# A change to a kernel

A Trainium2 kernel in raw Bass. Each change is traced through the code before it is run; then its result is given, and at the end why.

## The inputs

From the reference program:

~~~python
kernel_name = 'mk_prb_d1_jaxref_r8_3fcf5b'
~~~

The reference program's inputs, by name, type and shape:

~~~text
L0_attn_x: float32 [2, 512, 512]
L0_attn_Wq: float32 [4096, 512]
L0_attn_Wk: float32 [1024, 512]
L0_attn_Wv: float32 [1024, 512]
L0_attn_Wo: float32 [512, 4096]
L0_ffn_router_w: float32 [512, 16]
L0_ffn_router_b: float32 [16]
L0_ffn_router_bias: float32 [16]
L0_ffn_ew1: float32 [16, 512, 128]
L0_ffn_eb1: float32 [16, 128]
L0_ffn_ew2: float32 [16, 512, 128]
L0_ffn_eb2: float32 [16, 128]
L0_ffn_ew3: float32 [16, 128, 512]
L0_ffn_eb3: float32 [16, 512]
L0_ffn_sw1: float32 [512, 256]
L0_ffn_sb1: float32 [256]
L0_ffn_sw2: float32 [512, 256]
L0_ffn_sb2: float32 [256]
L0_ffn_sw3: float32 [256, 512]
L0_ffn_sb3: float32 [512]
~~~

## The kernel

This version passes the check below. Parts that the changes do not touch are left out, as marked.

~~~python
from contextlib import ExitStack
import numpy as np
import concourse.bass as bass
from concourse import mybir
F32 = mybir.dt.float32
F32R = mybir.dt.float32r
BF16 = mybir.dt.bfloat16
ALU = mybir.AluOpType
ACT = mybir.ActivationFunctionType
AX_X = mybir.AxisListType.X
P = 128
B, T, D = 2, 512, 512
TB = T // P
NB = B * TB
HC = D // P
HEADS, KV = 32, 8
G = HEADS // KV
E, GROUPS, TOPG, TOPK = 16, 4, 2, 2
EG = E // GROUPS
SLOTS = E + 2
PAIRS = SLOTS // 2
EPS = 1e-5
BIG = 3.0e38
MASKED = -1.0e38
TR_BANKS, ROUTE_BANK, GATE_BANKS = (5, 6), 7, (4, 5)
LT_BANKS = (3, 4)
UP_BANKS, LIN_BANKS, DOWN_BANKS = (0, 1), (2, 3), (4, 5, 6, 7)
B3_BANKS = UP_BANKS + LIN_BANKS
S_BANKS, PROJ_BANK, OUT_BANK, PT_BANKS, OT_BANK = (0, 1, 2), 3, 4, (5, 6), 7
FIRST_Q_BANKS, FIRST_KV_BANKS, FIRST_KT_BANK = (3, 0, 1, 2), (4, 5), 6
SHARE = [((0, 1), (2, 3)), ((0, 1), (2, 3)), ((0,), (1,), (2,), (3,)), ((0,), (1,), (2,), (3,))]
HALVES = [((0,), (1,)), ((0,), (1,)), ((0, 1), (2, 3)), ((0, 1), (2, 3))]
USES = 12
USE0 = [0, 2, 4, 8]
TRS = 10
TR0 = [0, 1, 3, 6]
Q_SLOT, Q_ORDER = (4, 0, 1, 3), (1, 2, 4, 6)
K_SLOT, K_ORDER, V_SLOT, V_ORDER = 2, 3, 4, 5
def wait_count(eng, sem, value):
    if not isinstance(value, int) or value > 0:
        eng.wait_ge(sem, value)
def count(per_step, g, b, k):
    return (2 * per_step) * g + (per_step * b + k)
def block_before(g, b, i, n=1):
    i -= n
    return (g, b, i) if i >= 0 else (g, 0, i + TB) if b else (g - 1, 1, i + TB)
def build(nc, x, wq, wk, wv, wo, experts, eb3, router_w, router_b, router_bias,
          q_cos, q_sin, k_rot, out):
    gate_rows = nc.dram_tensor("gate_rows", (E, B * T), F32).ap()
    xt = x.rearrange("(n p) d -> n p d", p=P)
    ot = out.rearrange("(n p) d -> n p d", p=P)
    with ExitStack() as ctx:
        def sb(name, shape, dt=F32, stack=ctx):
            return stack.enter_context(nc.sbuf_tensor(name, shape, dt))
        def sem(name):
            return ctx.enter_context(nc.semaphore(name))
# ... lines 57 to 62 left out
        bank = [ctx.enter_context(nc.psum_tensor(f"bank{i}", [P, 512], F32)) for i in range(8)]
        raw = sb("raw", [P, 5, D])
# ... lines 65 to 86 left out
        before = sb("before", [P, E, E], stack=early)
# ... lines 88 to 102 left out
        qc = sb("qc", [P, T])
        qs = sb("qs", [P, T])
        kr = sb("kr", [P, TB, 3, 64])
        wo_hi = sb("wo_hi", [P, G, D], F32R)
        wo_lo = sb("wo_lo", [P, G, D], F32R)
# ... lines 108 to 113 left out
        rot = sb("rot", [P, 3, T])
# ... lines 115 to 142 left out
        raw_in = [sem(f"raw_in{s}") for s in range(5)]
        w_hi_ok, w_split, wo_hi_ok, wo_split = sem("w_hi_ok"), sem("w_split"), sem("wo_hi_ok"), sem("wo_split")
# ... lines 145 to 149 left out
        oT_hi_ok, oT_split, o_psum, o_added = (sem(n) for n in ("oT_hi_ok", "oT_split", "o_psum", "o_added"))
# ... lines 151 to 153 left out
        EXPERTS_DONE = NB
        @block.sync
        def _(sp):
            def load(slot, src):
                sp.dma_start(raw[:, slot, :], src).then_inc(raw_in[slot], 16)
            for n in range(NB):
                sp.dma_start(y[:, n, :], xt[n]).then_inc(x_in[n], 16)
# ... lines 161 to 184 left out
            sp.wait_ge(b3_added, EXPERTS_DONE)
            sp.dma_start(qc[:, :], q_cos).then_inc(tables_in, 16)
            sp.dma_start(qs[:, :], q_sin).then_inc(tables_in, 16)
            sp.dma_start(kr[:, :, :, :], k_rot).then_inc(tables_in, 16)
            def key_head(g, more):
                def row(t, n):
                    return t[bass.ds(n, 1), :, :].rearrange("a p n -> (a p) n")
                for c, order in enumerate((Q_ORDER[1], Q_ORDER[2], K_ORDER, Q_ORDER[3])):
                    sp.wait_ge(w_split, 6 * g + order)
                    load(c, row(wo, G * g + c))
                if more:
                    sp.wait_ge(w_split, 6 * g + V_ORDER)
                    load(Q_SLOT[0], row(wq, G * g + G))
                    sp.wait_ge(wo_split, 4 * g + 1)
                    load(Q_SLOT[1], row(wq, G * g + (G + 1)))
                    sp.wait_ge(wo_split, 4 * g + 3)
                    load(Q_SLOT[2], row(wq, G * g + (G + 2)))
                    load(K_SLOT, row(wk, g + 1))
                    sp.wait_ge(wo_split, 4 * g + 4)
                    load(Q_SLOT[3], row(wq, G * g + (G + 3)))
                    sp.wait_ge(w_split, 6 * g + (6 + Q_ORDER[0]))
                    load(V_SLOT, row(wv, g + 1))
# ... lines 207 to 214 left out
        def _(pool):
# ... lines 216 to 228 left out
            def split(hi, lo, src, hi_ok, lo_ok, n):
                nc.gpsimd.tensor_scalar(hi, src, 1.0, 1.0, ALU.mult, ALU.mult).then_inc(hi_ok, 1)
                pool.wait_ge(hi_ok, n)
                nc.gpsimd.tensor_tensor(lo, src, hi.bitcast(F32), ALU.subtract).then_inc(lo_ok, 1)
            def expert_weights(q):
                for s in range(2):
# ... lines 235 to 251 left out
            def add_q(g, b, h):
                pool.wait_ge(q_turned, count(4, g, b, h + 1))
                wait_count(pool, q_split, count(4, g, b, h))
                nc.gpsimd.tensor_tensor(rot[:, 2, :], rot[:, 0, :], rot[:, 1, :], ALU.add).then_inc(q_summed, 1)
            def add_k(g, b, i):
                pool.wait_ge(k_turned, count(2, g, b, i + 1))
                nc.gpsimd.tensor_tensor(ksum[:, 2 * i:2 * i + 2, :], krot[:, 0], krot[:, 1], ALU.add)\
                    .then_inc(k_summed, 1)
            def split_q(g, h, used):
                wait_count(pool, q_psum, used)
                pool.wait_ge(raw_in[Q_SLOT[h]], 32 * g + 16)
                pool.sem_inc(pool_free, 1)
                split(wq_hi[:, h, :], wq_lo[:, h, :], raw[:, Q_SLOT[h], :], w_hi_ok, w_split, 6 * g + Q_ORDER[h])
            def split_kv(g, kv, used):
                slot, order = ((K_SLOT, K_ORDER), (V_SLOT, V_ORDER))[kv]
                wait_count(pool, kv_psum, used)
                pool.wait_ge(raw_in[slot], 32 * g + (16, 32)[kv])
                pool.sem_inc(pool_free, 1)
                src = raw[:, slot, :].rearrange("p (c o) -> p c o", c=HC)
                split(wkv_hi[:, :, kv, :], wkv_lo[:, :, kv, :], src, w_hi_ok, w_split, 6 * g + order)
            def normalise(g, b, i):
                pool.wait_ge(rsum_ok, count(4, g, b, i + 1))
                pool.sem_inc(pool_free, 1)
                for h in range(G):
                    row = prob[:, i % 2, h, 0:P * (i + 1)]
                    last = nc.gpsimd.tensor_scalar(row, row, rsum[:, G * i + h:G * i + h + 1], 1.0, ALU.mult, ALU.mult)
                last.then_inc(prob_ok, 1)
# ... lines 279 to 318 left out
        def _(act):
            act.wait_ge(var_ready, 1)
            nc.scalar.activation(lnt[:, 1, :], lnt[:, 0, :], ACT.Sqrt).then_inc(std_ready, 1)
            for n in range(B * HC):
                c, b = n % HC, n // HC
                act.wait_ge(xT_psum, n + 1)
                nc.scalar.activation(xT_hi[:, c, b * T:(b + 1) * T], bank[TR_BANKS[n % 2]][:, :], ACT.Copy)\
                    .then_inc(xT_hi_ok, 1)
            act.wait_ge(lT_psum, 1)
            for j in range(B):
                last = nc.scalar.activation(lT[:, j * T:(j + 1) * T], bank[LT_BANKS[j]][0:E, :], ACT.Copy)
            last.then_inc(lT_copied, 1)
            act.wait_ge(shifted_ok, 1)
            nc.scalar.activation(score, score, ACT.Exp).then_inc(exp_ok, 1)
            def gates_in_rows():
                act.wait_ge(gT_psum, 1)
                for j in range(2):
                    last = nc.scalar.activation(gT[:, j * T:(j + 1) * T], bank[GATE_BANKS[j]][:, :], ACT.Copy)
                last.then_inc(gT_copied, 1)
            def pair(q):
                for t in range(4):
                    s, b = t % 2, t // 2
                    act.wait_ge(up_psum, 4 * q + (t + 1))
                    wait_count(act, h_ok, 4 * q + (t - 1))
                    nc.scalar.activation(act_out[:, t % 2, :], bank[UP_BANKS[t % 2]][:, :], ACT.Silu,
                                         bias=ebias[:, s, 0:1]).then_inc(silu_ok, 1)
                    act.wait_ge(h_ok, 4 * q + (t + 1))
                    nc.scalar.activation(h_hi[:, s, b, :], hid[:, t % 2, :], ACT.Copy).then_inc(h_hi_ok, 1)
            pair(0)
            gates_in_rows()
            with act.Fori(1, PAIRS) as q:
                pair(q)
            act.wait_ge(b3_added, EXPERTS_DONE)
            def hi_q(g, b, h):
                act.wait_ge(q_summed, count(4, g, b, h + 1))
                nc.scalar.activation(q_hi[:, b, h, :], rot[:, 2, :], ACT.Copy).then_inc(q_hi_ok, 1)
            def hi_v(g, b, i, at=PROJ_BANK):
                act.wait_ge(k_turned, count(2, g, b, i + 1))
                if i == 0:
                    wait_count(act, pv_done, count(TRS, g, b, TR0[TB - 1] + 2 - 2 * TRS))
                src = bank[at].rearrange("p (n k o) -> p n k o", n=2, k=2)[:, :, 1, :]
                nc.scalar.activation(v_hi[:, b, 2 * i:2 * i + 2, :], src, ACT.Copy).then_inc(v_hi_ok, 1)
            def hi_kT(g, b, at=PROJ_BANK):
                act.wait_ge(kT_psum, count(1, g, b, 1))
                nc.scalar.activation(kT_hi[:, b, :], bank[at][:, :], ACT.Copy).then_inc(kT_hi_ok, 1)
            def exps(g, b, i, m):
                use = USE0[i] + m
                act.wait_ge(max_ok, count(USES, g, b, use + 1))
                for k, h in enumerate(SHARE[i][m]):
                    col = slice(G * i + h, G * i + h + 1)
                    last = nc.scalar.activation(prob[:, i % 2, h, 0:P * (i + 1)],
                                                bank[S_BANKS[use % 3]][:, 256 * k:256 * k + P * (i + 1)], ACT.Exp,
                                                bias=nmax[:, col], accum_out=psum_row[:, col])
                last.then_inc(exps_ok, 1)
            def hi_oT(pg, pb, pi):
                act.wait_ge(pv_done, count(TRS, pg, pb, TR0[pi] + pi + 1))
                wait_count(act, o_psum, count(4, pg, pb, pi - 1))
                nc.scalar.activation(oT_hi[:, pi % 2], bank[OT_BANK].rearrange("p (h t) -> p h t", h=G), ACT.Copy)\
                    .then_inc(oT_hi_ok, 1)
            def hi_pT(g, b, n):
                act.wait_ge(pT_psum, count(TRS, g, b, n + 1))
                wait_count(act, pv_done, count(TRS, g, b, n - 1))
                nc.scalar.activation(pT_hi[:, n % 2, :], bank[PT_BANKS[n % 2]][:, :], ACT.Copy).then_inc(pT_hi_ok, 1)
            hi_v(0, 0, 0, FIRST_KV_BANKS[0])
            hi_q(0, 0, 0)
            hi_v(0, 0, 1, FIRST_KV_BANKS[1])
            hi_q(0, 0, 1)
            hi_kT(0, 0, FIRST_KT_BANK)
            hi_q(0, 0, 2)
            hi_q(0, 0, 3)
            def slot(g, b, i, more, begun):
                following = (g, 1) if b == 0 else (g + 1, 0)
                feeds = more or b == 0
                last = block_before(g, b, i)
                values = [last[:2] + (TR0[last[2]] + j,) for j in range(last[2] + 1)] if begun else []
                if i == 0 and begun:
                    hi_q(g, b, TB - 1)
                for part in HALVES[i][0]:
                    exps(g, b, i, part)
                for v in values[:2]:
                    hi_pT(*v)
                for part in HALVES[i][1]:
                    exps(g, b, i, part)
                if feeds and i:
                    hi_q(*following, i - 1)
                for v in values[2:]:
                    hi_pT(*v)
                if feeds and i < 2:
                    hi_v(*following, i)
                if feeds and i == 2:
                    hi_kT(*following)
                if begun:
                    hi_oT(*last)
                if b == 0 and i == 1:
                    wait_count(act, o_psum, 8 * g)
                    for c in range(G):
                        act.wait_ge(raw_in[c], 32 * g + 32)
                        nc.scalar.activation(wo_hi[:, c, :], raw[:, c, :], ACT.Copy).then_inc(wo_hi_ok, 1)
            def key_head(g, more, first=False):
                for n in range(B * TB):
                    slot(g, n // TB, n % TB, more, n > 0 or not first)
            key_head(0, True, first=True)
            with act.Fori(1, KV - 1) as g:
                key_head(g, True)
            key_head(KV - 1, False)
            for j in range(TB):
                hi_pT(KV - 1, 1, TR0[TB - 1] + j)
            hi_oT(KV - 1, 1, TB - 1)
        @block.vector
        def _(dve):
            done = [0]
            def link(ins):
                done[0] += 1
                ins.then_inc(chain, 1)
                dve.wait_ge(chain, done[0])
# ... lines 434 to 443 left out
            var, std, inv, tmp = (lnt[:, k, :] for k in range(4))
            nc.vector.tensor_scalar(var, mv[:, :, 1], EPS, None, ALU.add).then_inc(var_ready, 1)
            dve.wait_ge(std_ready, 1)
            link(nc.vector.reciprocal(inv, std))
            link(nc.vector.tensor_tensor(tmp, inv, inv, ALU.mult))
            link(nc.vector.tensor_tensor(tmp, tmp, var, ALU.mult))
            link(nc.vector.tensor_scalar(tmp, tmp, -0.5, 1.5, ALU.mult, ALU.add))
            link(nc.vector.tensor_tensor(inv, inv, tmp, ALU.mult))
            for n in range(NB):
                nc.vector.tensor_scalar(xn[:, n, :], y[:, n, :], mv[:, n, 0:1], inv[:, n:n + 1],
                                        ALU.subtract, ALU.mult).then_inc(xn_ready, 1)
            dve.wait_ge(small_in, 64)
            link(nc.vector.tensor_copy(rw_hi[:, :, :], rw[:, :, :]))
            nc.vector.tensor_tensor(rw_lo[:, :, :], rw[:, :, :], rw_hi[:, :, :].bitcast(F32), ALU.subtract)\
                .then_inc(rw_ok, 1)
            link(nc.vector.tensor_copy(b3_hi[:, :], b3[:, :]))
            link(nc.vector.tensor_tensor(b3_lo[:, :], b3[:, :], b3_hi[:, :].bitcast(F32), ALU.subtract))
            for n in range(B * HC):
# ... lines 462 to 464 left out
                nc.vector.tensor_tensor(xT_lo[:, c, span], bank[TR_BANKS[n % 2]][:, :], xT_hi[:, c, span].bitcast(F32),
                                        ALU.subtract).then_inc(xT_ok, 1)
            def hidden(q, t):
                s, b = t % 2, t // 2
# ... lines 469 to 475 left out
                nc.vector.scalar_tensor_tensor(h, bank[LIN_BANKS[t % 2]][:, :], ebias[:, s, 1:2],
                                               gate[:, s, b * T:(b + 1) * T], ALU.add, ALU.mult).then_inc(lin_ok, 1)
                dve.wait_ge(lin_ok, 4 * q + (t + 1))
                dve.wait_ge(silu_ok, 4 * q + (t + 1))
                nc.vector.tensor_tensor(h, h, act_out[:, t % 2, :], ALU.mult).then_inc(h_ok, 1)
                dve.wait_ge(h_hi_ok, 4 * q + (t + 1))
                nc.vector.tensor_tensor(h_lo[:, s, b, :], h, h_hi[:, s, b, :].bitcast(F32), ALU.subtract)\
                    .then_inc(h_split, 1)
            def over_blocks(row):
                return row.unsqueeze(1).broadcast_to([P, NB, E])
            def over_experts(col):
                return col.unsqueeze(2).broadcast_to([P, NB, E])
# ... lines 488 to 490 left out
            link(nc.vector.tensor_reduce(red[:, 0, :], score, AX_X, ALU.max))
            nc.vector.tensor_tensor(score, score, over_experts(red[:, 0, :]), ALU.subtract).then_inc(shifted_ok, 1)
            dve.wait_ge(exp_ok, 1)
            link(nc.vector.tensor_reduce(red[:, 1, :], score, AX_X, ALU.add))
            link(nc.vector.reciprocal(red[:, 2, :], red[:, 1, :]))
            link(nc.vector.tensor_tensor(score, score, over_experts(red[:, 2, :]), ALU.mult))
            link(nc.vector.tensor_tensor(score, score, over_blocks(rb[:, 1, :]), ALU.add))
            def top(result, v, n, k, between=lambda t: None):
                v_i = v.unsqueeze(3).broadcast_to([P, NB, n, n])
                v_j = v.unsqueeze(2).broadcast_to([P, NB, n, n])
                more, same = beat[:, 0, :, 0:n, 0:n], beat[:, 1, :, 0:n, 0:n]
                link(nc.vector.tensor_tensor(more, v_j, v_i, ALU.is_gt))
                link(nc.vector.tensor_tensor(same, v_j, v_i, ALU.is_equal))
                between(1)
                link(nc.vector.tensor_tensor(same, same, before[:, 0:n, 0:n].unsqueeze(1).broadcast_to([P, NB, n, n]),
                                             ALU.mult))
                link(nc.vector.tensor_tensor(more, more, same, ALU.add))
                between(2)
                link(nc.vector.tensor_reduce(result, more, AX_X, ALU.add))
                link(nc.vector.tensor_scalar(result, result, float(k), None, ALU.is_lt))
            dve.wait_ge(consts, 8)
            in_groups = score.rearrange("p n (g e) -> p n g e", g=GROUPS)
            link(nc.vector.tensor_reduce(grp[:, 0], in_groups, AX_X, ALU.max))
            top(grp[:, 1], grp[:, 0], GROUPS, TOPG)
            link(nc.vector.tensor_scalar(grp[:, 2], grp[:, 1], -1.0, BIG, ALU.add, ALU.mult))
            masked_groups = masked.rearrange("p n (g e) -> p n g e", g=GROUPS)
            link(nc.vector.tensor_tensor(masked_groups, in_groups,
                                         grp[:, 1].unsqueeze(3).broadcast_to([P, NB, GROUPS, EG]), ALU.mult))
            link(nc.vector.tensor_tensor(masked_groups, masked_groups,
                                         grp[:, 2].unsqueeze(3).broadcast_to([P, NB, GROUPS, EG]), ALU.add))
            hidden(0, 0)
            top(chosen, masked, E, TOPK, between=lambda t: hidden(0, t))
            nc.vector.tensor_tensor(gates[:, :, 0:E], score, chosen, ALU.mult).then_inc(gates_ok, 1)
            def add_down(q, b):
                for k in range(TB):
                    n = TB * b + k
                    dve.wait_ge(down_psum, 8 * q + (n + 1))
                    nc.vector.tensor_tensor(y[:, n, :], y[:, n, :], bank[DOWN_BANKS[n % 4]][:, :], ALU.add)\
                        .then_inc(down_added, 1)
            hidden(0, 3)
            add_down(0, 0)
            with dve.Fori(1, PAIRS) as q:
                hidden(q, 0)
                hidden(q, 1)
                add_down(q - 1, 1)
                hidden(q, 2)
                hidden(q, 3)
                add_down(q, 0)
            link(nc.vector.tensor_copy(gT_hi[:, :], gT[:, :]))
            nc.vector.tensor_tensor(gT_lo[:, :], gT[:, :], gT_hi[:, :].bitcast(F32), ALU.subtract).then_inc(gT_ok, 1)
            add_down(PAIRS - 1, 1)
            for n in range(NB):
                dve.wait_ge(b3_psum, n + 1)
                nc.vector.tensor_tensor(y[:, n, :], y[:, n, :], bank[B3_BANKS[n % 4]][:, :], ALU.add)\
                    .then_inc(b3_added, 1)
            dve.wait_ge(tables_in, 48)
            def turn_q(g, b, h, at=PROJ_BANK, between=lambda: None):
                q = bank[at]
                dve.wait_ge(q_psum, count(4, g, b, h + 1))
                wait_count(dve, q_summed, count(4, g, b, h))
                nc.vector.tensor_tensor(rot[:, 0, :], q[:, :], qc[:, :], ALU.mult)
                between()
                nc.vector.tensor_tensor(rot[0:64, 1, :], q[64:128, :], qs[64:128, :], ALU.mult)
                nc.vector.tensor_tensor(rot[64:128, 1, :], q[0:64, :], qs[0:64, :], ALU.mult).then_inc(q_turned, 1)
            def lo_q(g, b, h):
                dve.wait_ge(q_hi_ok, count(4, g, b, h + 1))
                nc.vector.tensor_tensor(q_lo[:, b, h, :], rot[:, 2, :], q_hi[:, b, h, :].bitcast(F32), ALU.subtract)\
                    .then_inc(q_split, 1)
            def turn_k(g, b, i, at=PROJ_BANK):
                k = bank[at].rearrange("p (n k f o) -> p n k f o", n=2, k=2, f=2)[:, :, 0]
                table = kr[:, 2 * i:2 * i + 2]
                one, two = (krot[:, m].rearrange("p n (f o) -> p n f o", f=2) for m in range(2))
                dve.wait_ge(kv_psum, count(2, g, b, i + 1))
                wait_count(dve, k_summed, count(2, g, b, i))
                nc.vector.tensor_tensor(one, k, table[:, :, 0:1, :].broadcast_to([P, 2, 2, 64]), ALU.mult)
                nc.vector.tensor_tensor(two[:, :, 0, :], k[:, :, 1, :], table[:, :, 1, :], ALU.mult)
                nc.vector.tensor_tensor(two[:, :, 1, :], k[:, :, 0, :], table[:, :, 2, :], ALU.mult)\
                    .then_inc(k_turned, 1)
            def lo_v(g, b, i, at=PROJ_BANK):
                src = bank[at].rearrange("p (n k o) -> p n k o", n=2, k=2)[:, :, 1, :]
                dve.wait_ge(v_hi_ok, count(2, g, b, i + 1))
                nc.vector.tensor_tensor(v_lo[:, b, 2 * i:2 * i + 2, :], src, v_hi[:, b, 2 * i:2 * i + 2, :].bitcast(F32),
                                        ALU.subtract).then_inc(v_split, 1)
            def lo_kT(g, b, at=PROJ_BANK):
                dve.wait_ge(kT_hi_ok, count(1, g, b, 1))
                nc.vector.tensor_tensor(kT_lo[:, b, :], bank[at][:, :], kT_hi[:, b, :].bitcast(F32),
                                        ALU.subtract).then_inc(kT_split, 1)
            def maxima(g, b, i, m):
                heads = SHARE[i][m]
                use, k = USE0[i] + m, len(heads)
                s = bank[S_BANKS[use % 3]][:, :].rearrange("p (k s) -> p k s", k=k)[:, :, 0:P * (i + 1)]
                dve.wait_ge(s_psum, count(USES, g, b, use + 1))
                col = G * i + heads[0]
                nc.vector.tensor_reduce(nmax[:, col:col + k], s, AX_X, ALU.max, negate=True).then_inc(max_ok, 1)
            def inverse_sums(g, b, i):
                dve.wait_ge(exps_ok, count(USES, g, b, USE0[i] + len(SHARE[i])))
                nc.vector.reciprocal(rsum[:, G * i:G * i + G], psum_row[:, G * i:G * i + G]).then_inc(rsum_ok, 1)
            def lo_oT(pg, pb, pi):
                dve.wait_ge(oT_hi_ok, count(4, pg, pb, pi + 1))
                nc.vector.tensor_tensor(oT_lo[:, pi % 2], bank[OT_BANK].rearrange("p (h t) -> p h t", h=G),
                                        oT_hi[:, pi % 2].bitcast(F32), ALU.subtract).then_inc(oT_split, 1)
            def add_out(pg, pb, pi):
                dve.wait_ge(o_psum, count(4, pg, pb, pi + 1))
                n = TB * pb + pi
                nc.vector.tensor_tensor(y[:, n, :], y[:, n, :], bank[OUT_BANK][:, :], ALU.add).then_inc(o_added, 1)
            def lo_pT(g, b, n):
                dve.wait_ge(pT_hi_ok, count(TRS, g, b, n + 1))
                nc.vector.tensor_tensor(pT_lo[:, n % 2, :], bank[PT_BANKS[n % 2]][:, :],
                                        pT_hi[:, n % 2, :].bitcast(F32), ALU.subtract).then_inc(pT_split, 1)
            turn_k(0, 0, 0, FIRST_KV_BANKS[0])
            turn_q(0, 0, 0, FIRST_Q_BANKS[0])
            lo_v(0, 0, 0, FIRST_KV_BANKS[0])
            turn_k(0, 0, 1, FIRST_KV_BANKS[1])
            lo_q(0, 0, 0)
            turn_q(0, 0, 1, FIRST_Q_BANKS[1])
            lo_v(0, 0, 1, FIRST_KV_BANKS[1])
            lo_q(0, 0, 1)
            turn_q(0, 0, 2, FIRST_Q_BANKS[2])
            lo_kT(0, 0, FIRST_KT_BANK)
            lo_q(0, 0, 2)
            turn_q(0, 0, 3, FIRST_Q_BANKS[3])
            lo_q(0, 0, 3)
            def slot(g, b, i, more, begun, begun2):
                following = (g, 1) if b == 0 else (g + 1, 0)
                feeds = more or b == 0
                last = block_before(g, b, i)
                values = [last[:2] + (TR0[last[2]] + j,) for j in range(last[2] + 1)] if begun else []
                ahead = list(HALVES[i][0])
                if feeds and i:
                    if i == 1:
                        turn_q(*following, i - 1)
                    else:
                        turn_q(*following, i - 1, between=lambda: maxima(g, b, i, ahead.pop(0)))
                if i == 0 and begun:
                    lo_q(g, b, TB - 1)
                for part in ahead:
                    maxima(g, b, i, part)
                for v in values[:2]:
                    lo_pT(*v)
                for part in HALVES[i][1]:
                    maxima(g, b, i, part)
                if feeds and i:
                    lo_q(*following, i - 1)
                for v in values[2:3]:
                    lo_pT(*v)
                if feeds and i < 2:
                    turn_k(*following, i)
                for v in values[3:]:
                    lo_pT(*v)
                inverse_sums(g, b, i)
                if feeds and i < 2:
                    lo_v(*following, i)
                if feeds and i == 2:
                    lo_kT(*following)
                if begun:
                    lo_oT(*last)
                if feeds and i == 3:
                    turn_q(*following, i)
                if begun2:
                    add_out(*block_before(g, b, i, 2))
                if b == 0 and i == 1:
                    for c in range(G):
                        dve.wait_ge(wo_hi_ok, 4 * g + (c + 1))
                        nc.vector.tensor_tensor(wo_lo[:, c, :], raw[:, c, :], wo_hi[:, c, :].bitcast(F32),
                                                ALU.subtract).then_inc(wo_split, 1)
            def key_head(g, more, first=False):
                for n in range(B * TB):
                    slot(g, n // TB, n % TB, more, n > 0 or not first, n > 1 or not first)
            key_head(0, True, first=True)
            with dve.Fori(1, KV - 1) as g:
                key_head(g, True)
            key_head(KV - 1, False)
            for j in range(TB):
                lo_pT(KV - 1, 1, TR0[TB - 1] + j)
            add_out(KV - 1, 1, TB - 2)
            lo_oT(KV - 1, 1, TB - 1)
            add_out(KV - 1, 1, TB - 1)
        @block.tensor
        def _(pe):
            def product(dst, terms, stop=True):
                for k, (a_hi, a_lo, c_hi, c_lo) in enumerate(terms):
                    nc.tensor.matmul(dst, a_lo, c_hi, start=k == 0, stop=False)
                    nc.tensor.matmul(dst, a_hi, c_lo, start=False, stop=False)
                    last = nc.tensor.matmul(dst, a_hi, c_hi, start=False, stop=stop and k == len(terms) - 1)
                return last
            pe.wait_ge(consts, 8)
# ... lines 677 to 692 left out
            def logits_by_token():
                pe.wait_ge(lT_copied, 1)
                for n in range(NB):
                    last = nc.tensor.transpose(bank[ROUTE_BANK][:, n * E:(n + 1) * E], lT[:, n * P:(n + 1) * P],
                                               ident[0:E, 0:E])
                last.then_inc(logits_ok, 1)
            def gates_in_rows():
                pe.wait_ge(gates_ok, 1)
                for n in range(NB):
                    last = nc.tensor.transpose(bank[GATE_BANKS[n // TB]][:, n % TB * P:(n % TB + 1) * P],
                                               gates[:, n, :], ident[:, :])
                last.then_inc(gT_psum, 1)
            def output_biases():
                pe.wait_ge(gT_ok, 1)
                pe.wait_ge(silu_ok, 4 * PAIRS)
                pe.wait_ge(lin_ok, 4 * PAIRS)
                for n in range(NB):
                    cols = slice(n * P, (n + 1) * P)
                    wait_count(pe, b3_added, n - 3)
                    product(bank[B3_BANKS[n % 4]][:, :],
                            [(gT_hi[:, cols], gT_lo[:, cols], b3_hi[:, :], b3_lo[:, :])]).then_inc(b3_psum, 1)
            def up(q, t):
                s, b = t % 2, t // 2
                span = slice(b * T, (b + 1) * T)
                if b == 0:
                    pe.wait_ge(ew_split, 6 * q + (2 + 2 * s))
                wait_count(pe, silu_ok, 4 * q + (t - 1))
                wait_count(pe, lin_ok, 4 * q + (t - 1))
                for m, banks in enumerate((UP_BANKS, LIN_BANKS)):
                    last = product(bank[banks[t % 2]][:, :],
                                   [(ew_hi[:, s, m, c * P:(c + 1) * P], ew_lo[:, s, m, c * P:(c + 1) * P],
                                     xT_hi[:, c, span], xT_lo[:, c, span]) for c in range(HC)])
                last.then_inc(up_psum, 1)
            def down(q, b):
                pe.wait_ge(h_split, 4 * q + (2 * b + 2))
                if b == 0:
                    pe.wait_ge(ew_split, 6 * q + 6)
                for k in range(TB):
                    n = TB * b + k
                    wait_count(pe, down_added, 8 * q + (n - 3))
                    cols = slice(k * P, (k + 1) * P)
                    product(bank[DOWN_BANKS[n % 4]][:, :],
                            [(h_hi[:, s, b, cols], h_lo[:, s, b, cols], ew_hi[:, s, 2, :], ew_lo[:, s, 2, :])
                             for s in range(2)]).then_inc(down_psum, 1)
# ... lines 737 to 753 left out
            output_biases()
            def project_q(g, b, h, c, weights, at=None):
                span = slice(b * T, (b + 1) * T)
                if c == 0 and weights:
# ... lines 758 to 769 left out
                if c == HC - 1:
                    last.then_inc(q_psum, 1)
            def project_kv(g, b, i, k, weights, at=None):
                if weights and k == 0:
                    pe.wait_ge(w_split, 6 * g + V_ORDER)
                if at is None and k == 0:
                    pe.wait_ge(q_turned, count(4, g, b, i))
                n = TB * b + 2 * i + k
                cols = slice(n * P, (n + 1) * P)
                last = product(bank[PROJ_BANK if at is None else at][:, k * 2 * P:(k + 1) * 2 * P],
                               [(xT_hi[:, c, cols], xT_lo[:, c, cols],
                                 wkv_hi[:, c].rearrange("p k o -> p (k o)"),
                                 wkv_lo[:, c].rearrange("p k o -> p (k o)")) for c in range(HC)])
                if k == 1:
                    last.then_inc(kv_psum, 1)
            def transpose_k(g, b, at=None):
                if at is None:
                    pe.wait_ge(q_turned, count(4, g, b, 2))
                pe.wait_ge(k_summed, count(2, g, b, 2))
                for k in range(TB):
                    last = nc.tensor.transpose(bank[PROJ_BANK if at is None else at][:, k * P:(k + 1) * P], ksum[:, k, :], ident[:, :])
                last.then_inc(kT_psum, 1)
            def scores(g, b, i, half):
                if i == 0:
                    pe.wait_ge(kT_split, count(1, g, b, 1))
                    pe.wait_ge(q_split, count(4, g, b, (2, 4)[half]))
                width = max(256, P * (i + 1))
                cols = slice(i * P, (i + 1) * P)
                for m in HALVES[i][half]:
                    use = USE0[i] + m
                    wait_count(pe, exps_ok, count(USES, g, b, use - 2))
                    for k, h in enumerate(SHARE[i][m]):
                        s = bank[S_BANKS[use % 3]]
                        product(s[:, 256 * k:256 * k + width],
                                [(q_hi[:, b, h, cols], q_lo[:, b, h, cols], kT_hi[:, b, 0:width], kT_lo[:, b, 0:width])],
                                stop=False)
                        diagonal = 256 * k + P * i
                        last = nc.tensor.matmul(s[:, diagonal:diagonal + P], ident16[:, :], causal[:, :],
                                                start=False, stop=True)
                    last.then_inc(s_psum, 1)
            def transpose_p(g, b, i, j):
                n = TR0[i] + j
                if j == 0:
                    pe.wait_ge(prob_ok, count(4, g, b, i + 1))
                wait_count(pe, pT_split, count(TRS, g, b, n - 1))
                for h in range(G):
                    last = nc.tensor.transpose(bank[PT_BANKS[n % 2]][:, h * P:(h + 1) * P],
                                               prob[:, i % 2, h, j * P:(j + 1) * P], ident[:, :])
                last.then_inc(pT_psum, 1)
            def values(g, b, i, j):
                n = TR0[i] + j
                pe.wait_ge(pT_split, count(TRS, g, b, n + 1))
                if j == 0:
                    wait_count(pe, oT_split, count(4, g, b, i))
                a_hi, a_lo, c_hi, c_lo = v_hi[:, b, j, :], v_lo[:, b, j, :], pT_hi[:, n % 2, :], pT_lo[:, n % 2, :]
                nc.tensor.matmul(bank[OT_BANK][:, :], a_lo, c_hi, start=j == 0, stop=False)
                nc.tensor.matmul(bank[OT_BANK][:, :], a_hi, c_lo, start=False, stop=False)
                nc.tensor.matmul(bank[OT_BANK][:, :], a_hi, c_hi, start=False, stop=j == i).then_inc(pv_done, 1)
            def project_out(pg, pb, pi, h, wo_of=None):
                if h == 0:
                    if wo_of is not None:
                        pe.wait_ge(wo_split, 4 * wo_of + 4)
                    pe.wait_ge(oT_split, count(4, pg, pb, pi + 1))
                    wait_count(pe, o_added, count(4, pg, pb, pi))
                dst, k = bank[OUT_BANK][:, :], pi % 2
                nc.tensor.matmul(dst, oT_lo[:, k, h], wo_hi[:, h, :], start=h == 0, stop=False)
                nc.tensor.matmul(dst, oT_hi[:, k, h], wo_lo[:, h, :], start=False, stop=False)
                last = nc.tensor.matmul(dst, oT_hi[:, k, h], wo_hi[:, h, :], start=False, stop=h == G - 1)
                if h == G - 1:
                    last.then_inc(o_psum, 1)
            pe.wait_ge(b3_added, EXPERTS_DONE)
            project_kv(0, 0, 0, 0, True, FIRST_KV_BANKS[0])
            project_kv(0, 0, 0, 1, True, FIRST_KV_BANKS[0])
            for h in range(G):
                if h == 1:
                    project_kv(0, 0, 1, 0, True, FIRST_KV_BANKS[1])
                    project_kv(0, 0, 1, 1, True, FIRST_KV_BANKS[1])
                for c in range(HC):
                    project_q(0, 0, h, c, True, FIRST_Q_BANKS[h])
                if h == 2:
                    transpose_k(0, 0, FIRST_KT_BANK)
            def slot(g, b, i, more, begun, begun2):
                ng, nb = (g, 1) if b == 0 else (g + 1, 0)
                last, last2 = block_before(g, b, i), block_before(g, b, i, 2)
                steps_q, steps_kv, steps_out = [], [], []
                if more or b == 0:
                    steps_q = [lambda c=c: project_q(ng, nb, i, c, b == 1) for c in range(HC)]
                    if i < 2:
                        steps_kv = [lambda k=k: project_kv(ng, nb, i, k, b == 1) for k in range(2)]
                    elif i == 2:
                        steps_kv = [lambda: transpose_k(ng, nb)]
                if begun2:
                    wo_of = g if b == 0 and i == 2 else None
                    steps_out = [lambda h=h: project_out(*last2, h, wo_of) for h in range(G)]
                fill = steps_q + steps_out if i == TB - 1 else steps_kv + steps_out + steps_q
                scores(g, b, i, 0)
                n = last[2] + 1 if begun else 0
                for j in range(min(2, n)):
                    transpose_p(*last, j)
                scores(g, b, i, 1)
                for j in range(n):
                    if fill:
                        fill.pop(0)()
                    values(*last, j)
                    if j + 2 < n:
                        transpose_p(*last, j + 2)
                for work in fill:
                    work()
            def key_head(g, more, first=False):
                for n in range(B * TB):
                    slot(g, n // TB, n % TB, more, n > 0 or not first, n > 1 or not first)
            key_head(0, True, first=True)
            with pe.Fori(1, KV - 1) as g:
                key_head(g, True)
            key_head(KV - 1, False)
            last = (KV - 1, 1, TB - 1)
            transpose_p(*last, 0)
            transpose_p(*last, 1)
            for j in range(TB):
                project_out(KV - 1, 1, TB - 2, j)
                values(*last, j)
                if j + 2 < TB:
                    transpose_p(*last, j + 2)
            for h in range(G):
                project_out(*last, h)
def rotary_tables():
    half = P // 2
    inv = 1.0 / 500000.0 ** (np.arange(0, P, 2, dtype=np.float32) / P)
    wavelen = 2.0 * np.pi / inv
    scaled = np.where(wavelen > 1024.0, inv / 8.0, inv)
    smooth = (1024.0 / wavelen - 1.0) / (4.0 - 1.0)
    smoothed = (1.0 - smooth) / 8.0 * inv + smooth * inv
    medium = (wavelen <= 1024.0) & (wavelen >= 256.0)
    freq = np.where(medium, smoothed, scaled).astype(np.float32)
    angle = np.arange(T, dtype=np.float32)[:, None] * freq[None, :]
    cos, sin = np.cos(angle), np.sin(angle)
    scale = np.float32(1.0 / np.sqrt(P))
# ... lines 907 to 910 left out
def kernel(L0_attn_x, L0_attn_Wq, L0_attn_Wk, L0_attn_Wv, L0_attn_Wo, L0_ffn_router_w, L0_ffn_router_b,
# ... lines 912 to 915 left out
    def heads(w, n):
        return np.asarray(w).reshape(n, P, HC, P).transpose(0, 3, 2, 1).reshape(n, P, D)
    def halves(w):
        w = np.asarray(w)
        return np.moveaxis(w.reshape(*w.shape[:-1], 2, P), -2, 0)
    def rows(w1):
        return w1.reshape(SLOTS, HC, P, P).transpose(0, 2, 1, 3).reshape(SLOTS, P, D)
# ... lines 923 to 945 left out
    args = [nc.dram_tensor(k, a.shape, mybir.dt.from_np(a.dtype), kind="ExternalInput").ap()
            for k, a in arrays.items()]
    result = nc.dram_tensor("result", (B * T, D), F32, kind="ExternalOutput").ap()
# ... lines 949 to 952 left out
~~~

## The check

Each version is built for the chip and then run in the instruction-level simulator with its race detector on. The run must end, and the outputs must be finite and agree with the reference within bounds. A version can fail by a data race, a semaphore race, a deadlock, NaN or inf, wrong values, a read of memory that it has not written, or a refusal by the build. The simulator fills memory that was never written with NaN and refuses most reads of bytes that still belong to an earlier tile.

## Change 1, to the kernel above

~~~diff
--- before.py
+++ after.py
@@ -372,7 +372,7 @@
                 last.then_inc(exps_ok, 1)
             def hi_oT(pg, pb, pi):
                 act.wait_ge(pv_done, count(TRS, pg, pb, TR0[pi] + pi + 1))
-                wait_count(act, o_psum, count(4, pg, pb, pi - 1))
+                wait_count(act, o_psum, count(4 * G, pg, pb, G * (pi - 1)))
                 nc.scalar.activation(oT_hi[:, pi % 2], bank[OT_BANK].rearrange("p (h t) -> p h t", h=G), ACT.Copy)\
                     .then_inc(oT_hi_ok, 1)
             def hi_pT(g, b, n):
@@ -386,34 +386,56 @@
             hi_kT(0, 0, FIRST_KT_BANK)
             hi_q(0, 0, 2)
             hi_q(0, 0, 3)
+            def hi_wo(g, c):
+                if not isinstance(g, int) or g > 0:
+                    act.wait_ge(o_psum, 32 * g + (c - 3))
+                act.wait_ge(raw_in[c], 32 * g + 32)
+                nc.scalar.activation(wo_hi[:, c, :], raw[:, c, :], ACT.Copy).then_inc(wo_hi_ok, 1)
             def slot(g, b, i, more, begun):
                 following = (g, 1) if b == 0 else (g + 1, 0)
                 feeds = more or b == 0
                 last = block_before(g, b, i)
                 values = [last[:2] + (TR0[last[2]] + j,) for j in range(last[2] + 1)] if begun else []
-                if i == 0 and begun:
-                    hi_q(g, b, TB - 1)
-                for part in HALVES[i][0]:
-                    exps(g, b, i, part)
-                for v in values[:2]:
-                    hi_pT(*v)
-                for part in HALVES[i][1]:
-                    exps(g, b, i, part)
+                if i == 0:
+                    if begun:
+                        hi_q(g, b, TB - 1)
+                        hi_pT(*values[0])
+                    exps(g, b, 0, 0)
+                    if begun:
+                        hi_pT(*values[1])
+                    exps(g, b, 0, 1)
+                    for v in values[2:]:
+                        hi_pT(*v)
+                    if feeds:
+                        hi_v(*following, 0)
+                if i == 1:
+                    hi_pT(*values[0])
+                    exps(g, b, 1, 0)
+                    if b == 0:
+                        hi_wo(g, 0)
+                    exps(g, b, 1, 1)
+                    if b == 0:
+                        hi_wo(g, 1)
+                if i >= 2:
+                    exps(g, b, i, 0)
+                    hi_pT(*values[0])
+                    exps(g, b, i, 1)
+                    hi_pT(*values[1])
+                    exps(g, b, i, 2)
+                    exps(g, b, i, 3)
+                    for v in values[2:]:
+                        hi_pT(*v)
                 if feeds and i:
                     hi_q(*following, i - 1)
-                for v in values[2:]:
-                    hi_pT(*v)
-                if feeds and i < 2:
-                    hi_v(*following, i)
                 if feeds and i == 2:
                     hi_kT(*following)
                 if begun:
                     hi_oT(*last)
+                if feeds and i == 1:
+                    hi_v(*following, 1)
                 if b == 0 and i == 1:
-                    wait_count(act, o_psum, 8 * g)
-                    for c in range(G):
-                        act.wait_ge(raw_in[c], 32 * g + 32)
-                        nc.scalar.activation(wo_hi[:, c, :], raw[:, c, :], ACT.Copy).then_inc(wo_hi_ok, 1)
+                    hi_wo(g, 2)
+                    hi_wo(g, 3)
             def key_head(g, more, first=False):
                 for n in range(B * TB):
                     slot(g, n // TB, n % TB, more, n > 0 or not first)
@@ -544,12 +566,12 @@
                 nc.vector.tensor_tensor(y[:, n, :], y[:, n, :], bank[B3_BANKS[n % 4]][:, :], ALU.add)\
                     .then_inc(b3_added, 1)
             dve.wait_ge(tables_in, 48)
-            def turn_q(g, b, h, at=PROJ_BANK, between=lambda: None):
-                q = bank[at]
+            def turn_q1(g, b, h, at=PROJ_BANK):
                 dve.wait_ge(q_psum, count(4, g, b, h + 1))
                 wait_count(dve, q_summed, count(4, g, b, h))
-                nc.vector.tensor_tensor(rot[:, 0, :], q[:, :], qc[:, :], ALU.mult)
-                between()
+                nc.vector.tensor_tensor(rot[:, 0, :], bank[at][:, :], qc[:, :], ALU.mult)
+            def turn_q2(g, b, h, at=PROJ_BANK):
+                q = bank[at]
                 nc.vector.tensor_tensor(rot[0:64, 1, :], q[64:128, :], qs[64:128, :], ALU.mult)
                 nc.vector.tensor_tensor(rot[64:128, 1, :], q[0:64, :], qs[0:64, :], ALU.mult).then_inc(q_turned, 1)
             def lo_q(g, b, h):
@@ -590,7 +612,7 @@
                 nc.vector.tensor_tensor(oT_lo[:, pi % 2], bank[OT_BANK].rearrange("p (h t) -> p h t", h=G),
                                         oT_hi[:, pi % 2].bitcast(F32), ALU.subtract).then_inc(oT_split, 1)
             def add_out(pg, pb, pi):
-                dve.wait_ge(o_psum, count(4, pg, pb, pi + 1))
+                dve.wait_ge(o_psum, count(4 * G, pg, pb, G * (pi + 1)))
                 n = TB * pb + pi
                 nc.vector.tensor_tensor(y[:, n, :], y[:, n, :], bank[OUT_BANK][:, :], ALU.add).then_inc(o_added, 1)
             def lo_pT(g, b, n):
@@ -598,61 +620,89 @@
                 nc.vector.tensor_tensor(pT_lo[:, n % 2, :], bank[PT_BANKS[n % 2]][:, :],
                                         pT_hi[:, n % 2, :].bitcast(F32), ALU.subtract).then_inc(pT_split, 1)
             turn_k(0, 0, 0, FIRST_KV_BANKS[0])
-            turn_q(0, 0, 0, FIRST_Q_BANKS[0])
+            turn_q1(0, 0, 0, FIRST_Q_BANKS[0])
+            turn_q2(0, 0, 0, FIRST_Q_BANKS[0])
             lo_v(0, 0, 0, FIRST_KV_BANKS[0])
             turn_k(0, 0, 1, FIRST_KV_BANKS[1])
             lo_q(0, 0, 0)
-            turn_q(0, 0, 1, FIRST_Q_BANKS[1])
+            turn_q1(0, 0, 1, FIRST_Q_BANKS[1])
+            turn_q2(0, 0, 1, FIRST_Q_BANKS[1])
             lo_v(0, 0, 1, FIRST_KV_BANKS[1])
             lo_q(0, 0, 1)
-            turn_q(0, 0, 2, FIRST_Q_BANKS[2])
+            turn_q1(0, 0, 2, FIRST_Q_BANKS[2])
+            turn_q2(0, 0, 2, FIRST_Q_BANKS[2])
             lo_kT(0, 0, FIRST_KT_BANK)
             lo_q(0, 0, 2)
-            turn_q(0, 0, 3, FIRST_Q_BANKS[3])
+            turn_q1(0, 0, 3, FIRST_Q_BANKS[3])
+            turn_q2(0, 0, 3, FIRST_Q_BANKS[3])
             lo_q(0, 0, 3)
+            def lo_wo(g, c):
+                dve.wait_ge(wo_hi_ok, 4 * g + (c + 1))
+                nc.vector.tensor_tensor(wo_lo[:, c, :], raw[:, c, :], wo_hi[:, c, :].bitcast(F32),
+                                        ALU.subtract).then_inc(wo_split, 1)
             def slot(g, b, i, more, begun, begun2):
                 following = (g, 1) if b == 0 else (g + 1, 0)
                 feeds = more or b == 0
                 last = block_before(g, b, i)
                 values = [last[:2] + (TR0[last[2]] + j,) for j in range(last[2] + 1)] if begun else []
-                ahead = list(HALVES[i][0])
-                if feeds and i:
-                    if i == 1:
-                        turn_q(*following, i - 1)
-                    else:
-                        turn_q(*following, i - 1, between=lambda: maxima(g, b, i, ahead.pop(0)))
-                if i == 0 and begun:
-                    lo_q(g, b, TB - 1)
-                for part in ahead:
-                    maxima(g, b, i, part)
-                for v in values[:2]:
-                    lo_pT(*v)
-                for part in HALVES[i][1]:
-                    maxima(g, b, i, part)
-                if feeds and i:
-                    lo_q(*following, i - 1)
-                for v in values[2:3]:
-                    lo_pT(*v)
-                if feeds and i < 2:
-                    turn_k(*following, i)
-                for v in values[3:]:
-                    lo_pT(*v)
-                inverse_sums(g, b, i)
-                if feeds and i < 2:
-                    lo_v(*following, i)
+                maxima(g, b, i, 0)
+                if i == 0:
+                    if begun:
+                        lo_q(g, b, TB - 1)
+                    for v in values[:2]:
+                        lo_pT(*v)
+                    maxima(g, b, 0, 1)
+                    for v in values[2:3]:
+                        lo_pT(*v)
+                    inverse_sums(g, b, 0)
+                    for v in values[3:]:
+                        lo_pT(*v)
+                    if feeds:
+                        turn_k(*following, 0)
+                        lo_v(*following, 0)
+                if i == 1:
+                    if feeds:
+                        turn_q1(*following, 0)
+                    lo_pT(*values[0])
+                    if feeds:
+                        turn_q2(*following, 0)
+                    maxima(g, b, 1, 1)
+                    if b == 0:
+                        lo_wo(g, 0)
+                        lo_wo(g, 1)
+                    inverse_sums(g, b, 1)
+                    if feeds:
+                        lo_q(*following, 0)
+                if i >= 2:
+                    if feeds:
+                        turn_q1(*following, i - 1)
+                    maxima(g, b, i, 1)
+                    for v in values[:2]:
+                        lo_pT(*v)
+                    if feeds:
+                        turn_q2(*following, i - 1)
+                    maxima(g, b, i, 2)
+                    maxima(g, b, i, 3)
+                    for v in values[2:]:
+                        lo_pT(*v)
+                    inverse_sums(g, b, i)
+                    if feeds:
+                        lo_q(*following, i - 1)
                 if feeds and i == 2:
                     lo_kT(*following)
                 if begun:
                     lo_oT(*last)
+                if feeds and i == 1:
+                    turn_k(*following, 1)
+                    lo_v(*following, 1)
+                if b == 0 and i == 1:
+                    lo_wo(g, 2)
+                    lo_wo(g, 3)
                 if feeds and i == 3:
-                    turn_q(*following, i)
+                    turn_q1(*following, 3)
+                    turn_q2(*following, 3)
                 if begun2:
                     add_out(*block_before(g, b, i, 2))
-                if b == 0 and i == 1:
-                    for c in range(G):
-                        dve.wait_ge(wo_hi_ok, 4 * g + (c + 1))
-                        nc.vector.tensor_tensor(wo_lo[:, c, :], raw[:, c, :], wo_hi[:, c, :].bitcast(F32),
-                                                ALU.subtract).then_inc(wo_split, 1)
             def key_head(g, more, first=False):
                 for n in range(B * TB):
                     slot(g, n // TB, n % TB, more, n > 0 or not first, n > 1 or not first)
@@ -826,17 +876,16 @@
                 nc.tensor.matmul(bank[OT_BANK][:, :], a_hi, c_lo, start=False, stop=False)
                 nc.tensor.matmul(bank[OT_BANK][:, :], a_hi, c_hi, start=False, stop=j == i).then_inc(pv_done, 1)
             def project_out(pg, pb, pi, h, wo_of=None):
+                if wo_of is not None:
+                    pe.wait_ge(wo_split, 4 * wo_of + (h + 1))
                 if h == 0:
-                    if wo_of is not None:
-                        pe.wait_ge(wo_split, 4 * wo_of + 4)
                     pe.wait_ge(oT_split, count(4, pg, pb, pi + 1))
                     wait_count(pe, o_added, count(4, pg, pb, pi))
                 dst, k = bank[OUT_BANK][:, :], pi % 2
                 nc.tensor.matmul(dst, oT_lo[:, k, h], wo_hi[:, h, :], start=h == 0, stop=False)
                 nc.tensor.matmul(dst, oT_hi[:, k, h], wo_lo[:, h, :], start=False, stop=False)
                 last = nc.tensor.matmul(dst, oT_hi[:, k, h], wo_hi[:, h, :], start=False, stop=h == G - 1)
-                if h == G - 1:
-                    last.then_inc(o_psum, 1)
+                last.then_inc(o_psum, 1)
             pe.wait_ge(b3_added, EXPERTS_DONE)
             project_kv(0, 0, 0, 0, True, FIRST_KV_BANKS[0])
             project_kv(0, 0, 0, 1, True, FIRST_KV_BANKS[0])
@@ -861,14 +910,21 @@
                 if begun2:
                     wo_of = g if b == 0 and i == 2 else None
                     steps_out = [lambda h=h: project_out(*last2, h, wo_of) for h in range(G)]
-                fill = steps_q + steps_out if i == TB - 1 else steps_kv + steps_out + steps_q
+                if i == TB - 1:
+                    fill = steps_out[:1] + steps_q + steps_out[1:]
+                else:
+                    fill = steps_out[:2] + steps_kv + steps_out[2:] + steps_q
+                n = last[2] + 1 if begun else 0
                 scores(g, b, i, 0)
-                n = last[2] + 1 if begun else 0
                 for j in range(min(2, n)):
                     transpose_p(*last, j)
+                if i == 0 and fill:
+                    fill.pop(0)()
                 scores(g, b, i, 1)
+                if i in (1, 2) and fill:
+                    fill.pop(0)()
                 for j in range(n):
-                    if fill:
+                    if fill and (i, j) not in ((0, 0), (2, 1)):
                         fill.pop(0)()
                     values(*last, j)
                     if j + 2 < n:
~~~

### Trace

1. Hunks in order, no judgement.
 - ACT `hi_oT`: threshold on `o_psum` rescaled to 4*G per half.
 - ACT: new `hi_wo(g, c)` writes `wo_hi[:, c]` and waits `o_psum >= 32*g + (c - 3)`. `slot` reorders `exps`, `hi_pT`, `hi_v`, `hi_wo`.
 - DVE: `turn_q` split into `turn_q1` (rot 0) and `turn_q2` (rot 1, `q_turned`).
 - DVE `add_out`: threshold rescaled.
 - DVE: `lo_wo` introduced, preamble rewritten, `slot` reordered (`maxima`, `lo_pT`, `inverse_sums`, `turn_k`, `lo_v`, `lo_wo`).
 - PE `project_out`: `wo_split` awaited per h, `o_psum` incremented per h.
 - PE `slot`: new `fill` order and pop places (banks 3, 4, 7).

2. `o_psum` arithmetic. Each block now adds 4, so a head adds 32. `add_out(pg,pb,pi)` waits 32pg+16pb+4(pi+1), which is the fourth matmul group of its own block. `hi_oT` waits for 4(pi-1), so block pi-2 is complete before `oT_hi[:, pi % 2]` is rewritten. For the first two blocks of head 0 the values are -4 and 0, and `wait_count` skips them. The final value is 256; `add_out(7,1,3)` waits 224+16+16 = 256. Every printed user of the semaphore is converted.

3. Does `hi_wo` overwrite a row still being read? The last reader of row c under head g-1 is block (g-1,1,3), h=c. That increment brings `o_psum` to 32g-4+c+1 = 32g+c-3, exactly the wait. The Trainium skill says matmuls complete in program order, so the h=c increment also covers the two matmuls before it. For g=0 there is no earlier reader. `wo_lo[:, c]` is written after `wo_hi_ok >= 4g+c+1`, hence after the same point. New values reach PE through `wo_split >= 4g+h+1` in slot (g,0,2), the first block of head g. Closed on both sides.

4. Is `raw` reloaded too soon? SP loads slot 0 after `wo_split` 4g+1, slots 1 and 2 after 4g+3, slot 3 after 4g+4. `lo_wo` runs c=0,1,2,3, each after its ACT copy, so counts keep their meaning.

5. Slot (g,0,1), the tightest. PE: scores use 2, transpose of block 0, scores use 3 (`exps_ok >= 24g+1`), out0, out1, values 0, kv0, kv1, out2, out3, q1. ACT: `hi_pT`, exps use 2, `hi_wo` 0, exps use 3, `hi_wo` 1, `hi_q`, `hi_oT`, `hi_v`, `hi_wo` 2, 3. Can `hi_wo(g,0)` block out0? Out0 follows scores use 3, which needs only use 0's exps. Out0 needs `oT_split` 8g and `o_added` 8g-1, both from DVE slot (g,0,0). Out1 adds no wait. DVE: max, `turn_q1`, `lo_pT`, `turn_q2`, max, `lo_wo` 0 and 1, inverse, `lo_q`, `lo_oT`, `turn_k`, `lo_v`, `lo_wo` 2 and 3, `add_out`. kv0 waits for q0 turned, available after `turn_q2`; `lo_oT` needs values 0, which precedes kv0 on PE; `hi_v` follows `hi_oT` just as `turn_k` follows `lo_oT`. Out2 follows kv1 and feeds `hi_wo` 2. No cycle among the three.

6. Slot 0. PE: scores use 0, transposes 0 and 1, out0, scores use 1, values 0, transpose 2, out1, values 1, transpose 3, kv0, values 2, kv1, values 3, out2, out3, q0. Scores use 1 needs `q_split` 4, supplied by `lo_q`, placed directly after max 0. Transpose 2 needs only the first `lo_pT`; `hi_pT` of value 2 needs `pv_done` of value 0. ACT's `exps(0,1)` precedes it and needs max 1, which DVE reaches after `lo_pT` 0 and 1. `turn_k` needs kv1, ahead of values 3, whose split DVE has already made. `hi_v` i=0 waits for values 0 and 1 of the old block (20g-2 for following (g,1)). `hi_v` i=1 has no such wait, but slot 0's `hi_oT` on ACT waited for all of block 3, value 20g. Closed.

7. Slot 2. Use 7 needs `exps_ok` 5, given by `exps(2,0)`. PE then runs out0, out1, values 0, values 1, kT. kT waits for q1 turned; `turn_q2` follows max 1 and two `lo_pT`, whose transposes precede these fills. `k_summed` comes from `turn_k` in slot 1. Rows 2 and 3 of wo were completed in slot 1. Slot 3: uses 8 to 11, out0, values 0, transpose 2, q c0, values 1, q c1, values 2. Q3's wait inside `project_q` is in omitted lines; if it asks for q2 turned, `turn_q2` depends on max 1 and `lo_pT` 0 and 1 only, not on values 1.

8. Edge trips. First head n=0: `values` is empty, `fill` is kv+q, kv0 pops before scores use 1 and waits `q_turned >= 4`, given by the DVE preamble. n=1: kv0 pops after scores use 3 and waits 5; `turn_q2` follows `lo_pT(values[0])`, whose transpose precedes kv0. n=2: out h waits `wo_split` h+1. Last head b=1: `feeds` is false, only outs fill; the guard `if fill` and the final loop run all four.

9. Buffers with weaker-looking order. `prob[:, i % 2]` is rewritten by slot i's exps; block i-2 was transposed in slot i-1, and ACT took every `hi_pT` of it before leaving that slot. In slot 1 that is one value, and `values[0]` covers it. S banks: use-2 in `scores` still covers the occupant use-3, and exps stay in ascending use. `rot[:, 0]` is written after `q_summed`; `q_turned` sits on the last of three DVE writes, strict FIFO, with unrelated bank reads between. `add_q` waits `q_split` before replacing `rot[:, 2]`. `rsum` and `nmax` are reused only four slots later, after `lo_pT` and `exps_ok` waits.

10. Pool's slot order is left out. Could it now deadlock? Slots 1 to 3 place `lo_pT` of block i-1 ahead of `turn_q2(i-1)`, while formerly `turn_q` came first. A Pool that ran `add_q(following, i-1)` before `normalise(i-1)` would close a cycle. Old DVE issued `inverse_sums(i-1)` a slot earlier than that turn, so the natural order is normalise first, but no printed line proves it. Other constraints survive: old `lo_q(0)` before `turn_k(1)` already forced `add_q` before `add_k(1)`, and old `lo_q(i-1)` before `inverse_sums(i)` forced `add_q(i-1)` before `normalise(i)`. Both fit the new sequence. Open only for the first point.

11. Weighing. No printed count, bank or buffer shows a fault, and no space grows. The riskiest new access is the early write of `wo_hi[:, c]` inside slot 1, closed by `act.wait_ge(o_psum, 32 * g + (c - 3))`. The residual risk is a cycle through the unseen Pool order. The forecast is a pass.

Verdict before the run: it passes the check (chance of passing: 84 in 100).

### Result

The version passed the check.

## Why change 1 passed

A near version deadlocked:

~~~text
DeadlockException: Deadlock detected!
simulate(): machine quiescent with 45 timeline(s) still parked — deadlock:
  core 0 I-1805: parked on SemWait { wait: SyncWait { sync_type: semaphore, id: 154, ant_name: Some("wo_hi_ok"), wait_mode: sem_ge_imm, wait_value: Some(1), wait_reg: None }, receive_overhead_ns: 7 }
  core 0 I-3326: parked on SemWait { wait: SyncWait { sync_type: semaphore, id: 165, ant_name: Some("v_split"), wait_mode: sem_ge_imm, wait_value: Some(4), wait_reg: None }, receive_overhead_ns: 29 }
[cut]
~~~

From that version to this one:

~~~diff
--- before.py
+++ after.py
@@ -388,5 +388,6 @@
             hi_q(0, 0, 3)
             def hi_wo(g, c):
-                wait_count(act, o_psum, 32 * g + (c + 1))
+                if not isinstance(g, int) or g > 0:
+                    act.wait_ge(o_psum, 32 * g + (c - 3))
                 act.wait_ge(raw_in[c], 32 * g + 32)
                 nc.scalar.activation(wo_hi[:, c, :], raw[:, c, :], ACT.Copy).then_inc(wo_hi_ok, 1)
~~~

The easiest place to break is the early write of `wo_hi[:, c, :]` inside slot (g,0,1). It must follow the last read of row c, yet must not wait for anything that needs the new row. Block (g-1,1,3) brings `o_psum` from 32g-4 to 32g, so its matmuls for row c end at 32g-4+c+1. `act.wait_ge(o_psum, 32 * g + (c - 3))` asks exactly that. PE issues this block in slot (g,0,1), and head 0 skips the wait.

The near version asked for `32 * g + (c + 1)`, which is the increment of block (g,0,0), row c, issued in slot (g,0,2). That block first executes `pe.wait_ge(wo_split, 4 * wo_of + (h + 1))`, and `lo_wo` behind it needs `wo_hi_ok`, which is the copy ACT holds back. This closes a cycle, already in head 0, where no output projection runs before that slot.

The message fits: `wo_hi_ok` parked at 1 is the wait in `lo_wo(0, 0)`. `v_split` parked at 4 is likely a consequence: two from the opening, one from slot 0, and the fourth comes from `lo_v(*following, 1)`, behind `lo_wo` on DVE. The line that awaits it is not printed. The rule comes from the code's counts.

On a chip. No chip run of this version is shown, and a pass in the simulator leaves that open.

The trace in hindsight. The forecast was right. Step 3 decided it: the last reader of row c ends at 32g+c-3, with nothing to await at g=0. Step 5 added the missing half, that PE reaches those increments without needing the new rows. The near version's run confirms how narrow this is: four counts more deadlocks. 

Step 10 rested on left-out Pool lines and kept open a cycle between `add_q` and `normalise`; the pass settles that doubt for this program. Step 7 left a wait inside `project_q` conditional, and the pass settles that too.

To carry over. When a bulk overwrite is split by row and moved earlier, recount each row's wait as the previous round's last reader. Then check that the producer of that count, first round included, does not itself wait for the new row.
